# A change to a kernel

A Trainium2 kernel in raw Bass. Each change is traced through the code before it is run; then its result is given, and at the end why.

## The inputs

From the reference program:

~~~python
kernel_name = 'mk_perceiver_d2_seqx_r4_f1c90a'
~~~

The reference program's inputs, by name, type and shape:

~~~text
x: float32 [8, 64, 512]
ctx_1024: float32 [8, 1601, 256]
mask_BxS2_bf1: bool [8, 1601]
L0_xattn_Wq: float32 [512, 512]
L0_xattn_bq: float32 [512]
L0_xattn_Wk: float32 [256, 512]
L0_xattn_bk: float32 [512]
L0_xattn_Wv: float32 [256, 512]
L0_xattn_bv: float32 [512]
L0_xattn_Wkv_dca: float32 [256, 1024]
L0_xattn_bkv_dca: float32 [1024]
L0_xattn_qn_w: float32 [32]
L0_xattn_qn_b: float32 [32]
L0_xattn_kn_w: float32 [32]
L0_xattn_kn_b: float32 [32]
L0_xattn_kn_dca_w: float32 [32]
L0_xattn_kn_dca_b: float32 [32]
L0_xattn_Wo: float32 [512, 512]
L0_xattn_bo: float32 [512]
L0_attn_W_Q: float32 [16, 128, 512]
L0_attn_W_K: float32 [16, 128, 512]
L0_attn_W_V: float32 [16, 128, 512]
L0_attn_W_O: float32 [16, 512, 128]
L0_ffn_gate_w: float32 [8, 512]
L0_ffn_w_up: float32 [1408, 512]
L0_ffn_w_gate: float32 [1408, 512]
L0_ffn_w_down: float32 [512, 1408]
L0_ffn_up_A: float32 [8, 16, 512]
L0_ffn_up_B: float32 [8, 1408, 16]
L0_ffn_gate_A: float32 [8, 16, 512]
L0_ffn_gate_B: float32 [8, 1408, 16]
L0_ffn_down_A: float32 [8, 16, 1408]
L0_ffn_down_B: float32 [8, 512, 16]
L1_xattn_Wq: float32 [512, 2048]
L1_xattn_Wk: float32 [256, 1024]
L1_xattn_Wv: float32 [256, 1024]
L1_xattn_Wo: float32 [2048, 512]
L1_attn_w_qkv: float32 [2560, 512]
L1_attn_w_o: float32 [512, 2048]
L1_ffn_w_up: float32 [1024, 512]
L1_ffn_w_down: float32 [512, 1024]
~~~

## The kernel

This version passes the check below. Parts that the changes do not touch are left out, as marked.

~~~python
from contextlib import ExitStack
import numpy as np
import concourse.bass as bass
import concourse.mybir as mybir
F32 = mybir.dt.float32
F32R = mybir.dt.float32r
BF16 = mybir.dt.bfloat16
U8 = mybir.dt.uint8
U32 = mybir.dt.uint32
ALU = mybir.AluOpType
ACT = mybir.ActivationFunctionType
AX = mybir.AxisListType
P = 128
B, S, D = 8, 64, 512
T = B * S // P
DC = D // P
# ... lines 17 to 21 left out
LN_EPS = 1e-5
def spread(ap, n):
    return ap.unsqueeze(2).broadcast_to([ap.shape[0], ap.shape[1], n])
class Stage:
    held = []
    def __init__(self, nc, name):
        self.nc, self.name, self.stack = nc, name, ExitStack()
# ... lines 29 to 36 left out
    def sem(self, name):
        Stage.held.append(self.nc.alloc_semaphore(f"{self.name}_{name}"))
        return Stage.held[-1]
class Bank:
    def __init__(self, st, ps, index, uses):
        self.at, self.uses = ps[:, index, :], uses
        self.full, self.free = st.sem(f"full{index}"), st.sem(f"free{index}")
# ... lines 44 to 51 left out
class Schedule:
    def __init__(self, steps):
        self.steps, self.part, self.place, self.counts = steps, None, {}, {}
    def begin(self, part):
        self.part = part
    def add(self, name, bank):
# ... lines 58 to 61 left out
        bank, n = self.place[part, name]
# ... lines 63 to 65 left out
def split(v, hi, lo, exact):
    return v.tensor_tensor(lo, exact, hi.bitcast(F32), ALU.subtract)
# ... lines 68 to 71 left out
class Link:
    def __init__(self, st, name):
        self.sem, self.n = st.sem(name), 0
# ... lines 75 to 80 left out
def sequences(ap, t):
    return ap.rearrange("p k (s b r n) -> p k s b r n", b=2, r=2, n=S)[:, :, t // 2, :, t % 2, :]
class NormTranspose:
    def __init__(self, st, c, ps, banks=(0, 1), transposed=True, apart=False):
        self.c, self.ps, self.banks, self.transposed, self.apart = c, ps, banks, transposed, apart
        self.stats = st.sb("ln_stats", [P, T, 6])
        self.meanvar = st.sb("ln_meanvar", [P, T, 2])
        self.rstd = st.sb("ln_rstd", [P, T])
        self.stats_done = st.sem("ln_stats_done")
        self.meanvar_done = st.sem("ln_meanvar_done")
        self.rstd_done = st.sem("ln_rstd_done")
        self.xn_done = st.sem("ln_xn_done")
        self.flipped = st.sem("ln_flipped")
        self.xT_done = st.sem("ln_xT_done")
    def vector(self, v):
        c = self.c
        for t in range(T + 1):
            if t < T:
                v.bn_stats(self.stats[:, t, :], c.X[:, t, :]).then_inc(self.stats_done, 1)
            if t >= 1:
                v.wait_ge(self.stats_done, t)
                v.bn_aggr(self.meanvar[:, t - 1, :], self.stats[:, t - 1, :]).then_inc(self.meanvar_done, 1)
        for t in range(T):
            v.wait_ge(self.rstd_done, 2 * t + 2)
            v.tensor_scalar(c.xn[:, t, :], c.X[:, t, :], self.meanvar[:, t, 0:1], self.rstd[:, t:t + 1],
                            ALU.subtract, ALU.mult).then_inc(self.xn_done, 1)
    def gpsimd(self, g):
        for t in range(T):
            rstd = self.rstd[:, t:t + 1]
            g.wait_ge(self.meanvar_done, t + 1)
            g.tensor_scalar(rstd, self.meanvar[:, t, 1:2], LN_EPS, None, ALU.add).then_inc(self.rstd_done, 1)
            g.wait_ge(self.rstd_done, 2 * t + 1)
            g.tensor_tensor(rstd, rstd, self.c.minus_half[:, 0:1], ALU.pow).then_inc(self.rstd_done, 1)
    def tensor(self, pe):
        c = self.c
        for t in range(T):
            pe.wait_ge(self.xn_done, t + 1)
            if t >= 2:
                pe.wait_ge(self.xT_done, t - 1)
            for k in range(DC):
                mm = pe.transpose(self.ps[:, self.banks[t % 2], k * P:(k + 1) * P],
                                  c.xn[:, t, k * P:(k + 1) * P], c.ident[:, :])
            mm.then_inc(self.flipped, 1)
    def scalar(self, act):
        c = self.c
        for t in range(T):
            act.wait_ge(self.flipped, t + 1)
            src = self.ps[:, self.banks[t % 2], :].rearrange("p (k n) -> p k n", k=DC)
            if self.apart:
                act.activation(sequences(c.xT[:, :, :], t), src.rearrange("p k (b n) -> p k b n", b=2), ACT.Copy
# ... lines 131 to 136 stand in the diff
        with nc.Block() as block:
            @block.sync
            def _(sp):
                sp.dma_start(c.X[:, :, :], x.rearrange("b s d -> (b s) d").rearrange("(t p) d -> p t d", p=P)
                             ).then_inc(loaded, 16)
                sp.dma_start(c.ident[:, :], c.tables["identity"]).then_inc(loaded, 16)
# ... lines 143 to 155 left out
class SmallSoftmax:
    def __init__(self, st, scale, mask, groups=T, keys=P):
        self.scale, self.mask, self.groups, self.keys = scale, mask, groups, keys
        self.logits = [st.sb(f"logits{i}", [P, groups, keys]) for i in range(2)]
        self.probs = [st.sb(f"probs{i}", [P, groups, keys]) for i in range(2)]
        self.rowmax = st.sb("rowmax", [P, 2, groups])
        self.rowsum = st.sb("rowsum", [P, 2, groups])
        self.scores_ready = st.sem("scores_ready")
        self.masked = st.sem("masked")
        self.max_done = st.sem("max_done")
        self.shifted = st.sem("shifted")
        self.exp_done = st.sem("exp_done")
        self.sum_done = st.sem("sum_done")
        self.inverse_done = st.sem("inverse_done")
        self.probs_ready = st.sem("probs_ready")
        self.probs_flipped = st.sem("probs_flipped")
    def vector_before_exp(self, v, bank, par, n, released=None):
        L = self.logits[par]
# ... lines 174 to 179 left out
        v.tensor_reduce(self.rowmax[:, par, :], L[:, :, :], AX.X, ALU.max).then_inc(self.max_done, 1)
# ... lines 181 to 222 left out
        ps = st.psum()
# ... lines 224 to 242 left out
def x0_queries_and_side_keys(nc, c, d, ps, qT, wkv, bk, kn, ctxT, load_context):
    with Stage(nc, "x0a") as st:
        ln = NormTranspose(st, c, ps)
        exact = st.sb("exact", [P, CC, 2, 2, 8 * HD0])
        wq = st.sb("wq", [P, DC, D])
# ... lines 248 to 271 left out
        zeroed = st.sem("zeroed")
# ... lines 273 to 278 left out
        rstd = st.sem("rstd")
        normed = st.sem("normed")
        flipped = st.sem("flipped")
# ... lines 282 to 293 left out
        with nc.Block() as block:
            @block.sync
            def _(sp):
# ... lines 297 to 308 left out
                for j in range(4):
                    rows = slice(32 * j, 32 * j + 32)
# ... lines 311 to 317 left out
            def _(g):
                ln.gpsimd(g)
                for j in range(4):
                    rows = slice(32 * j, 32 * j + 32)
# ... lines 322 to 529 left out
def x0_main_attention(nc, c, d, ps, qT, wkv, bk, kn, ctxT, y, load_context, y_loaded, load_output):
    with Stage(nc, "x0b") as st:
# ... lines 532 to 590 left out
        zeroed, ready, prepared = st.sem("zeroed"), st.sem("ready"), st.sem("prepared")
        y_hi, y_done = st.sem("y_hi"), st.sem("y_done")
        k_done, sq_done, w_made, w_done, rstd_done = (st.sem("k_done"), st.sem("sq_done"), st.sem("w_made"),
                                                      st.sem("w_done"), st.sem("rstd_done"))
# ... lines 595 to 601 left out
        apart = st.sem("apart")
# ... lines 603 to 614 left out
        with nc.Block() as block:
# ... lines 616 to 800 left out
                steps(lambda e: deviations(0, e[1], e[2]) if e[0] == "T" else None, step)
            @block.vector
            def _(v):
# ... lines 804 to 845 left out
                def step(part, seq, n):
# ... lines 847 to 904 left out
                    if f is not None:
# ... lines 906 to 908 left out
                        for j in range(4):
                            rows = slice(32 * j, 32 * j + 32)
# ... lines 911 to 922 left out
            def _(act):
                def take(seq, e):
# ... lines 925 to 942 left out
                    if e[0] == "W":
                        _, half, j = e
                        rows = 32 * chunks[j][1]
# ... lines 946 to 970 left out
                def place_queries(seq, half):
                    for j in range(4):
                        rows = slice(32 * j, 32 * j + 32)
# ... lines 974 to 1001 left out
def x0_output(nc, c, d, ps, ctxT, wo, bo, wo_loaded):
    with Stage(nc, "x0c") as st:
        projected, biased = st.sem("projected"), st.sem("biased")
        with nc.Block() as block:
# ... lines 1006 to 1014 left out
            def _(v):
                v.wait_ge(wo_loaded, 32)
                for t in range(T):
                    v.tensor_tensor(c.X[:, t, :], c.X[:, t, :], bo[:, :], ALU.add).then_inc(biased, 1)
# ... lines 1019 to 1023 left out
def self_attention_0(nc, c, d):
    with Stage(nc, "a0") as st:
        ps = st.psum()
# ... lines 1027 to 1032 left out
        xT = split_pair("xT", [P, DC, B * S])
        zT = [split_pair(f"zT{u}", [P, 2, T // 2, P]) for u in range(2)]
        zeros = st.sb("zeros", [P, P], F32R)
        qk = [[st.sb(f"qk{u}{k}", [P, B * S]) for k in range(2)] for u in range(2)]
# ... lines 1037 to 1048 stand in the diff
        z_hi, z_done = st.sem("z_hi"), st.sem("z_done")
        projected, apart = st.sem("projected"), st.sem("apart")
# ... lines 1051 to 1053 left out
        def window(h, text):
            return [(h + {"W": 1, "N": -1, "F": -1, "V": -1, "O": -2}.get(w[0], 0), w[0], int(w[1:] or 0))
                    for w in text.split()]
        EVEN = "W0 P0 N W1 W2 P1 O F S V G"
        ODD = "W0 P0 N W1 P1 P2 P3 W2 O F S V G"
# ... lines 1059 to 1065 stand in the diff
            return window(0, EVEN) + window(1, "P0 N P1 P2 P3 O F S V G") + window(2, "N O F V") + window(3, "O")
        sched = Schedule(STEPS)
        for part in ("prologue", "body", "last"):
# ... lines 1069 to 1075 stand in the diff
                    fill += 2
        def wait_free(pe, part, i, name):
# ... lines 1078 to 1092 left out
        with nc.Block() as block:
# ... lines 1094 to 1113 left out
            def _(g):
                ln.gpsimd(g)
            @block.tensor
# ... lines 1117 to 1133 stand in the diff
                            second, second_done = wait_free(pe, part, i, (off, op, 1))
                        if op == "W" and k == 0:
                            pe.wait_ge(wn_loaded[u], 48 * nth + 48)
                        if op == "G":
                            pe.wait_ge(won_loaded[u], 16 * nth + 16)
                        if op in "WG":
                            for j in range(DC):
                                src = wn[u][k][:, j * P:(j + 1) * P] if op == "W" else won[u][:, j, :]
                                mm = pe.transpose(out[:, j * P:(j + 1) * P], src, c.ident[:, :])
                            mm.then_inc(done, 1)
                        if op == "P":
# ... lines 1145 to 1149 left out
                            else:
                                for n in range(2):
                                    rows = slice((2 * (k - 2) + n) * P, (2 * (k - 2) + n) * P + P)
# ... lines 1153 to 1173 left out
                        if op == "V":
                            wait_copied(pe, part, i, (off, "F", 0))
                            pe.wait_ge(v_done, nth + 1)
                            pe.sem_inc(apart, 1)
# ... lines 1178 to 1184 left out
                        if op == "O":
# ... lines 1186 to 1188 left out
                            for t in range(T):
                                mm = matmul3(pe, ps[:, 4 + t, :], [a[:, t % 2, t // 2, :] for a in zT[u]],
# ... lines 1191 to 1207 stand in the diff
                            sm.scalar_exp(act, u, h)
                            continue
                        src, done = wait_full(act, part, i, (off, op, k))
                        if op == "W":
                            hi = wvT[0][:, :, u, :] if k == 2 else wT[u][k][0][:, :, :]
                            act.activation(hi, src.rearrange("p (j e) -> p j e", j=DC), ACT.Copy).then_inc(wT_hi, 1)
                        if op == "G":
# ... lines 1215 to 1234 left out
            def _(v):
                for sem in free:
# ... lines 1237 to 1249 stand in the diff
                                v.wait_ge(z_hi, 2 * h + (r + 1))
                                split(v, *[a[:, r, :, :].rearrange("p s n -> p (s n)") for a in zT[u]], src[:, 0:T * S]
# ... lines 1252 to 1255 left out
                        if op in "WG":
# ... lines 1257 to 1264 left out
                            split(v, hi, lo, src).then_inc(done, 1)
                            wait_copied(v, part, i, (off, op, k))
                            v.sem_inc(wT_done if op == "W" else wo_done, 1)
# ... lines 1268 to 1281 left out
        ps = st.psum()
# ... lines 1283 to 1289 left out
def ffn_routing(nc, c, d, ps, cb, mk, a0, ad, bdT):
    with Stage(nc, "fr") as st:
        ln = NormTranspose(st, c, ps)
# ... lines 1293 to 1424 left out
def ffn_hidden(nc, c, d, ps, cb, mk, a0, ad, bdT):
    with Stage(nc, "fh") as st:
# ... lines 1427 to 1435 left out
        xT = split_pair("xT", [P, DC, B * S])
# ... lines 1437 to 1439 left out
        both = [st.sb(f"both{u}", [P, B * S]) for u in range(2)]
        mixed = split_pair("mixed", [P, HT, B * S])
        low = [st.sb(f"low{s}", [P, B * S]) for s in range(2)]
        zeros = st.sb("zeros", [P, P])
        loaded = [st.sem(f"loaded{u}") for u in range(2)]
        loaded_d = [st.sem(f"loaded_d{u}") for u in range(2)]
        x_hi, x_done = st.sem("x_hi"), st.sem("x_done")
        w_hi, w_done = st.sem("w_hi"), st.sem("w_done")
# ... lines 1448 to 1454 left out
        zeroed = st.sem("zeroed")
        apart = st.sem("apart")
# ... lines 1457 to 1459 left out
        U, G, LOW = ps[:, 2, :], ps[:, 3, :], (ps[:, 4, :], ps[:, 5, :])
        def window(off, text):
            return [(off + {"W": 1, "w": 1, "L": 1, "l": 1, "A": -1}.get(w[0], 0), w[0], int(w[1:] or 0))
                    for w in text.split()]
# ... lines 1464 to 1473 left out
        for part in ("prologue", "body", "last"):
# ... lines 1475 to 1498 left out
        with nc.Block() as block:
            @block.sync
            def _(sp):
                def load(u, m):
                    rows = bass.ds(m * P, P)
# ... lines 1504 to 1621 left out
            def _(v):
# ... lines 1623 to 1631 left out
                def body(part, i, first):
                    for off, op, k in plan(part):
                        u, h = (off + 1) % 2, first + off
                        if op in "wld":
# ... lines 1636 to 1647 left out
                            v.sem_inc(wd_done if op == "d" else w_done, 1)
                        if op == "G":
                            v.wait_ge(silu_done, 2 * h + k + 3)
                            v.wait_ge(g_ready, 2 * h + k + 1)
                            v.tensor_tensor(prod[k], silu[k], G, ALU.mult).then_inc(prod_done, 1)
                            v.wait_ge(prod_done, 2 * h + k + 3)
                            v.tensor_tensor(ch[u][k], prod[k], cb[k][:, :], ALU.mult).then_inc(ch_done, 1)
                            if k == 1:
                                v.wait_ge(ch_done, 2 * h + 2)
                                if part != "prologue":
                                    v.wait_ge(mixed_done, h)
                                    v.sem_inc(apart, 1)
# ... lines 1660 to 1665 left out
                ins.then_inc(zeroed, 1)
                v.wait_ge(zeroed, 2)
                v.tensor_tensor(low[0][:, :], low[0][:, :], low[1][:, :], ALU.add).then_inc(low_done, 1)
# ... lines 1669 to 1671 left out
H1, HD1, KV1 = 16, 128, 8
# ... lines 1673 to 1676 left out
def cross_attention_1(nc, c, d):
    with Stage(nc, "x1") as st:
        ps = st.psum()
# ... lines 1680 to 1691 left out
                sp.dma_start(y[0:TAIL1, FULL, :], row[FULL * P:KEYS]).then_inc(y_loaded[j], 16)
        x1_queries(nc, c, d, ps, qz, wkT, mask8, load_context, mask_loaded)
# ... lines 1694 to 1718 stand in the diff
                for b in range(B):
                    keys = d["mask_BxS2_bf1"][b:b + 1, :]
                    sp.dma_start(mask8[KT * b:KT * b + FULL, :], keys[:, 0:FULL * P].rearrange("a (t p) -> (a t) p", p=P)
                                 ).then_inc(mask_loaded, 16)
                    sp.dma_start(mask8[KT * b + FULL:KT * b + KT, 0:TAIL1], keys[:, FULL * P:KEYS]).then_inc(mask_loaded, 16)
# ... lines 1724 to 1732 stand in the diff
                    for m in range(2):
                        for k in range(CC):
# ... lines 1735 to 1745 stand in the diff
                    mm.then_inc(q_banks[h % 2].full, 1)
            @block.scalar
# ... lines 1748 to 1779 stand in the diff
    with Stage(nc, "x1b") as st:
        LIFE, LAG_SUB, LAG_HI, LAG_LO, LAG_PV = 17, 14, 15, 16, 17
        SLOTS = LIFE + 1
        COLS = H1 * S // 2
        yv = [st.sb(f"yv{i}", [P, KT, DKV], F32R) for i in range(2)]
        yT = [st.sb(f"yT{i}", [P, CC, KEYS], F32R) for i in range(2)]
        qy = [st.sb(f"qy{i}", [P, CC, H1 * S], F32R) for i in range(2)]
# ... lines 1787 to 1789 left out
        py = st.sb("py", [P, CC, COLS])
# ... lines 1791 to 1831 left out
        apart = st.sem("apart")
# ... lines 1833 to 2114 left out
def x1_output(nc, c, d, ps, zT):
    with Stage(nc, "x1c") as st:
        G = 2
        split_pair = lambda name, shape: [st.sb(f"{name}{i}", shape, F32R) for i in ("hi", "lo")]
        wo = [st.sb(f"wo{i}", [P, G, D]) for i in range(H1 // G)]
        w2 = [split_pair(f"w{u}", [P, G, D]) for u in range(2)]
        z2 = [split_pair(f"z{u}", [P, G, B * S]) for u in range(2)]
        loaded, projected = [st.sem(f"loaded{i}") for i in range(H1 // G)], st.sem("projected")
        w_hi, z_hi, w_done, z_done = st.sem("w_hi"), st.sem("z_hi"), st.sem("w_done"), st.sem("z_done")
        used = st.sem("used")
        with nc.Block() as block:
# ... lines 2126 to 2145 left out
            def _(act):
                for i in range(H1 // G):
                    if i >= 2:
                        act.wait_ge(used, i - 1)
                    act.activation(z2[i % 2][0][:, :, :], zT[:, G * i:G * i + G, :], ACT.Copy).then_inc(z_hi, 1)
                    act.wait_ge(loaded[i], 16)
                    act.activation(w2[i % 2][0][:, :, :], wo[i][:, :, :], ACT.Copy).then_inc(w_hi, 1)
            @block.vector
            def _(v):
                for i in range(H1 // G):
                    v.wait_ge(z_hi, i + 1)
                    split(v, z2[i % 2][0][:, :, :], z2[i % 2][1][:, :, :], zT[:, G * i:G * i + G, :]).then_inc(z_done, 1)
                    v.wait_ge(w_hi, i + 1)
                    split(v, w2[i % 2][0][:, :, :], w2[i % 2][1][:, :, :], wo[i][:, :, :]).then_inc(w_done, 1)
# ... lines 2160 to 2162 left out
HR, KVR, HDR = 32, 4, 64
PAIRSR = HR // KVR // 2
def self_attention_1(nc, c, d, load_after, gpsimd_after, scalar_after):
    with Stage(nc, "a1") as st:
        ps = st.psum()
# ... lines 2168 to 2175 left out
        xT = split_pair("xT", [P, DC, B * S])
        zT = [split_pair(f"zT{u}", [P, 2, T // 2, P]) for u in range(2)]
        zeros = st.sb("zeros", [P, P], F32R)
# ... lines 2179 to 2183 left out
        qT = [st.sb(f"qT{i}", [P, B * S]) for i in range(2)]
        kT = st.sb("kT", [P, B * S])
# ... lines 2186 to 2197 stand in the diff
        z_hi, z_done = st.sem("z_hi"), st.sem("z_done")
        v_done = st.sem("v_done")
# ... lines 2200 to 2202 left out
        apart = st.sem("apart")
# ... lines 2204 to 2206 left out
        def window(off, text):
            return [(off + {"W": 1, "Q": 1, "A": 1, "F": -1, "V": -1, "O": -2}.get(w[0], 0), w[0], int(w[1:] or 0))
                    for w in text.split()]
        HEAD = "W R0 F0 F1 O G S Q N V C"
        INNER = "W R0 F0 F1 O G S Q N V"
        TAIL = "W R0 A0 F0 F1 O G A1 S"
        PAIRS = KVR * PAIRSR
# ... lines 2214 to 2226 stand in the diff
            fill = 0
            for entry in plan(part):
                for name in fills(*entry):
                    sched.add(name, fill % 4)
                    fill += 1
                if part == "body" and entry in ((2, "B", 0), (1, "Q", 0), (3, "Q", 0)):
# ... lines 2233 to 2253 left out
        with nc.Block() as block:
            @block.sync
            def _(sp):
# ... lines 2257 to 2266 left out
                def reload(u, m):
                    sp.wait_ge(wT_done, m - 1)
                    sp.sem_inc(apart, 1)
                    load_query(u, m)
                    sp.wait_ge(wo_done, m - 1)
                    sp.sem_inc(apart, 1)
# ... lines 2273 to 2275 left out
                for dst, src in ((turn, c.tables["turn"]), (cosine, c.tables["cosine"]), (sine, c.tables["sine"])):
                    sp.dma_start(dst[:, :], src).then_inc(tables_loaded, 16)
                for b in range(2):
                    sp.dma_start(causal[S * b:S * b + S, :], c.tables["causal"][S * b:S * b + S, S * b:S * b + S]
                                 ).then_inc(tables_loaded, 16)
# ... lines 2281 to 2283 left out
                with sp.Fori(0, KVR - 1) as g:
                    sp.wait_ge(kv_done, 2 * g + 2)
                    sp.sem_inc(apart, 1)
# ... lines 2287 to 2293 left out
            def _(g_):
                ln.gpsimd(g_)
                g_.wait_ge(tables_loaded, 80)
                def body(part, i, first):
                    for off, op, k in plan(part):
# ... lines 2299 to 2305 left out
                        g_.sem_inc(apart, 1)
                        g_.tensor_tensor(straight[k][:, :], src[:, :], cosine[:, :], ALU.mult).then_inc(straight_done, 1)
                steps(g_, body)
                gpsimd_after(g_)
            @block.tensor
# ... lines 2311 to 2324 stand in the diff
                        nth = (PAIRSR // 2 * i if part != "prologue" else -2) + (1 + off // 2)
# ... lines 2326 to 2331 stand in the diff
                            for j in range(DC):
                                mm = pe.transpose(out[:, j * P:(j + 1) * P], wn[u][:, j * P:(j + 1) * P], c.ident[:, :])
                            mm.then_inc(done, 1)
                        if op == "G":
                            pe.wait_ge(won_loaded[u], 16 * nth + 16)
                            pe.sem_inc(apart, 1)
                            for j in range(DC):
                                mm = pe.transpose(out[:, j * P:(j + 1) * P], won[u][:, j, :], c.ident[:, :])
                            mm.then_inc(done, 1)
                        if op == "A":
                            if k == 0:
                                pe.wait_ge(kv_loaded, 32 * g + 32)
                            pe.sem_inc(apart, 1)
                            for j in range(DC):
                                mm = pe.transpose(out[:, j * HDR:(j + 1) * HDR], wkvn[k][:, j * P:(j + 1) * P],
                                                  c.ident[0:HDR, 0:HDR])
# ... lines 2348 to 2353 stand in the diff
                                pe.wait_ge(wT_done, m + 1)
                                w = [a[:, :].rearrange("p (j e) -> p j e", j=DC) for a in wT[u]]
                            for j in range(DC):
                                mm = matmul3(pe, out, [a[:, j, :] for a in w], [a[:, j, :] for a in xT],
# ... lines 2358 to 2363 stand in the diff
                                for j in range(DC):
                                    mm = pe.matmul(out[:, n * HDR:(n + 1) * HDR], c.xT[:, j, n * P:(n + 1) * P],
# ... lines 2366 to 2370 left out
                        if op == "S":
# ... lines 2372 to 2374 left out
                            for t in range(T):
                                for half in range(2):
                                    rows = slice(HDR * half, HDR * half + HDR)
# ... lines 2378 to 2383 left out
                        if op == "F":
                            pe.wait_ge(sm.probs_ready, 2 * m + k + 1)
                            pe.sem_inc(apart, 1)
# ... lines 2387 to 2390 left out
                        if op == "V":
# ... lines 2392 to 2396 left out
                            pe.sem_inc(apart, 1)
# ... lines 2398 to 2406 left out
                        if op == "O":
# ... lines 2408 to 2410 left out
                            for t in range(T):
                                mm = matmul3(pe, ps[:, 4 + t, :], [a[:, t % 2, t // 2, :] for a in zT[u]],
# ... lines 2413 to 2430 stand in the diff
                                sm.scalar_exp(act, half, 2 * m + half)
                            continue
                        if op == "V":
# ... lines 2434 to 2464 left out
            def _(v):
                for sem in (*free, rotated):
# ... lines 2467 to 2479 stand in the diff
                                v.wait_ge(z_hi, 2 * m + (r + 1))
                                split(v, *[a[:, r, :, :].rearrange("p s n -> p (s n)") for a in zT[u]], src[:, 0:T * S]
# ... lines 2482 to 2485 left out
                        if op in "WG":
# ... lines 2487 to 2489 left out
                            split(v, hi[:, :], lo[:, :], src).then_inc(done, 1)
                            wait_copied(v, part, i, (off, op, k))
                            v.sem_inc(lo_done, 1)
                        if op == "A":
                            if k == 0:
# ... lines 2495 to 2498 left out
                                split(v, wkT[0][:, :, 1, :], wkT[1][:, :, 1, :], both).then_inc(done, 1)
                            wait_copied(v, part, i, (off, op, k))
                            v.sem_inc(kv_done, 1)
                        if op == "R":
# ... lines 2503 to 2505 left out
                            v.tensor_tensor(crossed[:, :], src, sine[:, :], ALU.mult).then_inc(done, 1)
# ... lines 2507 to 2556 left out
def ternary_ffn(nc, c, d, wn, signed, wsum, loaded, signs_done, sums_done, low):
    with Stage(nc, "tf") as st:
        ps = st.psum()
        wq = [st.sb(f"wq{k}", [P, 4096], BF16) for k in range(2)]
# ... lines 2561 to 2565 left out
        xT = [st.sb(f"xT{i}", [P, DC, B * S], F32R) for i in ("hi", "lo")]
# ... lines 2567 to 2572 left out
        ln = NormTranspose(st, c, ps)
# ... lines 2574 to 2576 left out
        x_hi, x_done = st.sem("x_hi"), st.sem("x_done")
# ... lines 2578 to 2582 left out
        W, Y = ps[:, 2:4, :], ps[:, 6:8, :]
        both = lambda ap: ap.rearrange("p a n -> p (a n)")
# ... lines 2585 to 2588 left out
        with nc.Block() as block:
            @block.gpsimd
            def _(g):
                ln.gpsimd(g)
                for t in range(T):
                    rows = slice(t * P, (t + 1) * P)
# ... lines 2595 to 2675 left out
            def _(act):
# ... lines 2677 to 2683 left out
                def high(n):
                    t, down = items[n]
                    if down:
                        for o in range(2):
                            act.wait_ge(h_flipped, 2 * t + o + 1)
                            if t >= 1:
                                act.wait_ge(walsh_full, items.index((t - 1, 1)) + 1)
                            act.activation(both(hT[0][:, 4 * o:4 * o + 4, :]), ps[:, o, :], ACT.Copy).then_inc(h_hi, 1)
# ... lines 2692 to 2806 left out
    def __init__(self, sb, tables):
        self.X = sb("X", [P, T, D])
        self.xn = sb("xn", [P, T, D])
        self.xT = sb("xT", [P, DC, B * S])
        self.ident = sb("ident", [P, P])
        self.minus_half = sb("minus_half", [P, 16])
        self.tables = tables
# ... lines 2814 to 2843 left out
~~~

## The check

Each version is built for the chip and then run in the instruction-level simulator with its race detector on. The run must end, and the outputs must be finite and agree with the reference within bounds. A version can fail by a data race, a semaphore race, a deadlock, NaN or inf, wrong values, a read of memory that it has not written, or a refusal by the build. The simulator fills memory that was never written with NaN and refuses most reads of bytes that still belong to an earlier tile.

## Change 1, to the kernel above

~~~diff
--- before.py
+++ after.py
@@ -131,6 +131,53 @@
                                ).then_inc(self.xT_done, 1)
             else:
                 act.activation(c.xT[:, :, t * P:(t + 1) * P], src, ACT.Copy).then_inc(self.xT_done, 1)
+class NormSplit(NormTranspose):
+    def __init__(self, st, c, ps, banks, xT, apart=False):
+        super().__init__(st, c, ps, banks, apart=apart)
+        self.xT, self.x_hi, self.x_done = xT, st.sem("ln_x_hi"), st.sem("ln_x_done")
+    def turned(self, t):
+        src = self.ps[:, self.banks[t], :]
+        return src.rearrange("p (k b n) -> p k b n", k=DC, b=2) if self.apart else src.rearrange("p (k n) -> p k n", k=DC)
+    def tile(self, ap, t):
+        return sequences(ap[:, :, :], t) if self.apart else ap[:, :, t * P:(t + 1) * P]
+    def vector(self, v):
+        c = self.c
+        for t in range(T + 1):
+            if t < T:
+                v.bn_stats(self.stats[:, t, :], c.X[:, t, :]).then_inc(self.stats_done, 1)
+            if t >= 1:
+                v.wait_ge(self.stats_done, t)
+                v.bn_aggr(self.meanvar[:, t - 1, :], self.stats[:, t - 1, :]).then_inc(self.meanvar_done, 1)
+        for t in range(T):
+            v.wait_ge(self.rstd_done, t // 2 * 2 + 2)
+            v.tensor_scalar(c.xn[:, t, :], c.X[:, t, :], self.meanvar[:, t, 0:1], self.rstd[:, t:t + 1],
+                            ALU.subtract, ALU.mult).then_inc(self.xn_done, 1)
+    def gpsimd(self, g):
+        for h in range(T // 2):
+            rstd = self.rstd[:, 2 * h:2 * h + 2]
+            g.wait_ge(self.meanvar_done, 2 * h + 2)
+            g.tensor_scalar(rstd, self.meanvar[:, 2 * h:2 * h + 2, 1], LN_EPS, None, ALU.add).then_inc(self.rstd_done, 1)
+            g.wait_ge(self.rstd_done, 2 * h + 1)
+            g.tensor_tensor(rstd, rstd, self.c.minus_half[:, 0:2], ALU.pow).then_inc(self.rstd_done, 1)
+    def tensor(self, pe):
+        c = self.c
+        for t in range(T):
+            pe.wait_ge(self.xn_done, t + 1)
+            for k in range(DC):
+                mm = pe.transpose(self.ps[:, self.banks[t], k * P:(k + 1) * P], c.xn[:, t, k * P:(k + 1) * P], c.ident[:, :])
+            mm.then_inc(self.flipped, 1)
+    def scalar(self, act):
+        for t in range(T):
+            act.wait_ge(self.flipped, t + 1)
+            act.activation(self.tile(self.xT[0], t), self.turned(t), ACT.Copy).then_inc(self.x_hi, 1)
+    def scalar_exact(self, act):
+        for t in range(T):
+            act.wait_ge(self.x_done, t + 1)
+            act.activation(self.tile(self.c.xT, t), self.turned(t), ACT.Copy).then_inc(self.xT_done, 1)
+    def vector_low(self, v):
+        for t in range(T):
+            v.wait_ge(self.x_hi, t + 1)
+            split(v, self.tile(self.xT[0], t), self.tile(self.xT[1], t), self.turned(t)).then_inc(self.x_done, 1)
 def load_x(nc, c, x):
     with Stage(nc, "load") as st:
         loaded = st.sem("loaded")
@@ -1037,12 +1084,11 @@
         vn = st.sb("vn", [P, T, 2, P])
         pT = [st.sb(f"pT{u}", [P, T * S]) for u in range(2)]
         causal = st.sb("causal", [P, S])
-        ln = NormTranspose(st, c, ps, apart=True)
+        ln = NormSplit(st, c, ps, (4, 5, 6, 7), xT, apart=True)
         sm = SmallSoftmax(st, HDA ** -0.5, causal[:, :].unsqueeze(1).broadcast_to([P, T, S]), keys=S)
         wn_loaded = [st.sem(f"wn_loaded{u}") for u in range(2)]
         won_loaded = [st.sem(f"won_loaded{u}") for u in range(2)]
         mask_loaded, zeroed = st.sem("mask_loaded"), st.sem("zeroed")
-        x_hi, x_done = st.sem("x_hi"), st.sem("x_done")
         wT_hi, wT_done = st.sem("wT_hi"), st.sem("wT_done")
         wo_hi, wo_done = st.sem("wo_hi"), st.sem("wo_done")
         v_done = st.sem("v_done")
@@ -1059,7 +1105,7 @@
         STEPS = HA // 2 - 2
         def plan(part):
             if part == "prologue":
-                return ([(0, "W", k) for k in range(3)] + window(0, "W0 P0 W1 W2 P1 G S")
+                return ([(0, "W", 0), (0, "L", 0), (0, "W", 1), (0, "W", 2)] + window(0, "W0 P0 W1 W2 P1 G S")
                         + window(1, "W0 P0 N W1 P1 P2 P3 W2 F S V G"))
             if part == "body":
                 return window(0, EVEN) + window(1, ODD)
@@ -1069,7 +1115,7 @@
             sched.begin(part)
             fill = 0
             for h, op, k in plan(part):
-                for n in range({"N": 0, "O": 0, "V": 2}.get(op, 1)):
+                for n in range({"L": 0, "N": 0, "O": 0, "V": 2}.get(op, 1)):
                     sched.add((h, op, k + n), fill % 4)
                     fill += 1
                 if part == "body" and (op, k) == ("P", 3):
@@ -1117,17 +1163,13 @@
             def _(pe):
                 pe.sem_inc(sm.probs_flipped, 2)
                 pe.sem_inc(sm.masked, 2)
-                ln.tensor(pe)
-                pe.wait_ge(ln.xT_done, T)
-                pe.wait_ge(x_done, T)
-                pe.wait_ge(zeroed, 1)
-                for t in range(T):
-                    pe.matmul(ps[:, 4 + t, :], zeros[:, :], xT[0][:, 0, :], start=True, stop=False,
-                              skip_group_check=True)
                 def body(part, i, first):
                     for off, op, k in plan(part):
                         u, h = off % 2, first + off
                         nth = (i if part != "prologue" else -1) + (1 + off // 2)
+                        if op == "L":
+                            ln.tensor(pe)
+                            pe.wait_ge(ln.x_done, T)
                         if op in "WGPSFV":
                             out, done = wait_free(pe, part, i, (off, op, k))
                         if op == "V":
@@ -1191,17 +1233,19 @@
                                              [a[:, :] for a in woT[u]], start=False, stop=final, skip_group_check=True)
                                 if final:
                                     mm.then_inc(projected, 1)
+                    if part == "prologue":
+                        pe.wait_ge(zeroed, 1)
+                        for t in range(T):
+                            pe.matmul(ps[:, 4 + t, :], zeros[:, :], xT[0][:, 0, :], start=True, stop=False,
+                                      skip_group_check=True)
                 steps(pe, body)
             @block.scalar
             def _(act):
-                ln.scalar(act)
-                for t in range(T):
-                    act.wait_ge(ln.xT_done, t + 1)
-                    act.activation(sequences(xT[0][:, :, :], t), sequences(c.xT[:, :, :], t), ACT.Copy
-                                   ).then_inc(x_hi, 1)
                 def body(part, i, first):
                     for off, op, k in plan(part):
                         u, h = off % 2, first + off
+                        if op == "L":
+                            ln.scalar(act)
                         if op not in "WGPFVS":
                             continue
                         if op == "S":
@@ -1237,13 +1281,12 @@
                     v.sem_inc(sem, 1)
                 v.memset(zeros[:, :].bitcast(F32), 0.0).then_inc(zeroed, 1)
                 ln.vector(v)
-                for t in range(T):
-                    v.wait_ge(x_hi, t + 1)
-                    split(v, *[sequences(a[:, :, :], t) for a in (*xT, c.xT)]).then_inc(x_done, 1)
                 v.wait_ge(mask_loaded, 32)
                 def body(part, i, first):
                     for off, op, k in plan(part):
                         u, h = off % 2, first + off
+                        if op == "L":
+                            ln.vector_low(v)
                         if op == "V":
                             for r in range(2):
                                 src, done = wait_full(v, part, i, (off, op, r))
@@ -1694,25 +1737,27 @@
         x1_attention(nc, c, d, ps, qz, wkT, y, mask8, load_context, y_loaded, mask_loaded)
         x1_output(nc, c, d, ps, qz)
 def x1_queries(nc, c, d, ps, qz, wkT, mask8, load_context, mask_loaded):
+    PARTS = H1 // 2
     with Stage(nc, "x1a") as st:
-        ln = NormTranspose(st, c, ps)
         wq = st.sb("wq", [P, DC, H1 * HD1])
         w2 = [st.sb(f"wq{i}", [P, DC, H1 * HD1], F32R) for i in ("hi", "lo")]
         xT = [st.sb(f"xT{i}", [P, DC, B * S], F32R) for i in ("hi", "lo")]
+        ln = NormSplit(st, c, ps, (0, 1, 6, 7), xT)
         wk = st.sb("wk", [P, CC, KV1 * HD1])
-        w_hi, w_done, x_hi, x_done = st.sem("w_hi"), st.sem("w_done"), st.sem("x_hi"), st.sem("x_done")
-        wq_loaded, wk_loaded = [st.sem(f"wq_loaded{i}") for i in range(4)], st.sem("wk_loaded")
+        w_hi, w_done, first_done = st.sem("w_hi"), st.sem("w_done"), st.sem("first_done")
+        wq_loaded, wk_loaded = [st.sem(f"wq_loaded{i}") for i in range(PARTS)], st.sem("wk_loaded")
         mask_cleared = st.sem("mask_cleared")
-        part = lambda i: slice(i * H1 * HD1 // 4, (i + 1) * H1 * HD1 // 4)
+        part = lambda i: slice(i * H1 * HD1 // PARTS, (i + 1) * H1 * HD1 // PARTS)
         flips = [Bank(st, ps, 2 + i, 0) for i in range(2)]
         q_banks = [Bank(st, ps, 4 + i, 0) for i in range(2)]
         with nc.Block() as block:
             @block.sync
             def _(sp):
-                sp.dma_start(wk[:, :, :], d["L1_xattn_Wk"].rearrange("(c p) n -> p c n", p=P)).then_inc(wk_loaded, 16)
-                for i in range(4):
+                for i in range(PARTS):
                     sp.dma_start(wq[:, :, part(i)], d["L1_xattn_Wq"][:, part(i)].rearrange("(c p) n -> p c n", p=P)
                                  ).then_inc(wq_loaded[i], 16)
+                    if i == 0:
+                        sp.dma_start(wk[:, :, :], d["L1_xattn_Wk"].rearrange("(c p) n -> p c n", p=P)).then_inc(wk_loaded, 16)
                 for j in range(len(QUADS1)):
                     load_context(sp, d["ctx_1024"][0], j)
                 sp.wait_ge(mask_cleared, 1)
@@ -1724,9 +1769,12 @@
             @block.gpsimd
             def _(g):
                 ln.gpsimd(g)
+                g.wait_ge(w_hi, 1)
+                split(g, w2[0][:, :, part(0)], w2[1][:, :, part(0)], wq[:, :, part(0)]).then_inc(first_done, 1)
                 g.memset(mask8[:, :], 0).then_inc(mask_cleared, 1)
             @block.tensor
             def _(pe):
+                ln.tensor(pe)
                 pe.wait_ge(wk_loaded, 16)
                 for f in range(KV1 // 2):
                     out = flips[f % 2].wait_free(pe, 0, f // 2)
@@ -1735,11 +1783,13 @@
                             mm = pe.transpose(out[:, (2 * m + k) * P:(2 * m + k + 1) * P],
                                               wk[:, k, (2 * f + m) * P:(2 * f + m + 1) * P], c.ident[:, :])
                     mm.then_inc(flips[f % 2].full, 1)
-                ln.tensor(pe)
-                pe.wait_ge(x_done, T)
+                pe.wait_ge(ln.x_done, T)
                 for h in range(H1):
                     out = q_banks[h % 2].wait_free(pe, 0, h // 2)
-                    pe.wait_ge(w_done, h // (H1 // 4) + 1)
+                    if h < 2:
+                        pe.wait_ge(first_done, 1)
+                    else:
+                        pe.wait_ge(w_done, h // 2)
                     for j in range(DC):
                         mm = matmul3(pe, out, [a[:, j, h * P:(h + 1) * P] for a in w2], [a[:, j, :] for a in xT],
                                      start=(j == 0), stop=(j == DC - 1))
@@ -1748,32 +1798,26 @@
             def _(act):
                 for bank in (*flips, *q_banks):
                     act.sem_inc(bank.free, 1)
+                def high(i):
+                    act.wait_ge(wq_loaded[i], 16)
+                    act.activation(w2[0][:, :, part(i)], wq[:, :, part(i)], ACT.Copy).then_inc(w_hi, 1)
+                high(0)
+                ln.scalar(act)
+                high(1)
                 for f in range(KV1 // 2):
                     src = flips[f % 2].wait_full(act, 0, f // 2)
                     act.activation(wkT[:, 2 * f:2 * f + 2, :].rearrange("p m n -> p (m n)"), src, ACT.Copy
                                    ).then_inc(flips[f % 2].free, 1)
-                ln.scalar(act)
-                for t in range(T):
-                    act.wait_ge(ln.xT_done, t + 1)
-                    act.activation(xT[0][:, :, t * P:(t + 1) * P], c.xT[:, :, t * P:(t + 1) * P], ACT.Copy
-                                   ).then_inc(x_hi, 1)
-                def high(i):
-                    act.wait_ge(wq_loaded[i], 16)
-                    act.activation(w2[0][:, :, part(i)], wq[:, :, part(i)], ACT.Copy).then_inc(w_hi, 1)
-                high(0)
                 for h in range(H1):
-                    if h % 4 == 1 and h < H1 - 4:
-                        high(h // 4 + 1)
+                    if h % 2 == 0 and h < H1 - 4:
+                        high(h // 2 + 2)
                     src = q_banks[h % 2].wait_full(act, 0, h // 2)
                     act.activation(qz[:, h, :], src, ACT.Copy).then_inc(q_banks[h % 2].free, 1)
             @block.vector
             def _(v):
                 ln.vector(v)
-                for t in range(T):
-                    rows = slice(t * P, (t + 1) * P)
-                    v.wait_ge(x_hi, t + 1)
-                    split(v, xT[0][:, :, rows], xT[1][:, :, rows], c.xT[:, :, rows]).then_inc(x_done, 1)
-                for i in range(4):
+                ln.vector_low(v)
+                for i in range(1, PARTS):
                     v.wait_ge(w_hi, i + 1)
                     split(v, w2[0][:, :, part(i)], w2[1][:, :, part(i)], wq[:, :, part(i)]).then_inc(w_done, 1)
 def x1_attention(nc, c, d, ps, qz, wkT, y, mask8, load_context, y_loaded, mask_loaded):
@@ -2186,12 +2230,11 @@
         vn = st.sb("vn", [P, T * HDR])
         pT = [st.sb(f"pT{u}", [P, T * S]) for u in range(2)]
         causal = st.sb("causal", [P, S])
-        ln = NormTranspose(st, c, ps, apart=True)
+        ln = NormSplit(st, c, ps, (4, 5, 6, 7), xT, apart=True)
         sm = SmallSoftmax(st, HDR ** -0.5, causal[:, :].unsqueeze(1).broadcast_to([P, T, S]), keys=S)
         wn_loaded = [st.sem(f"wn_loaded{u}") for u in range(2)]
         won_loaded = [st.sem(f"won_loaded{u}") for u in range(2)]
         kv_loaded, tables_loaded, zeroed = st.sem("kv_loaded"), st.sem("tables_loaded"), st.sem("zeroed")
-        x_hi, x_done = st.sem("x_hi"), st.sem("x_done")
         wT_hi, wT_done = st.sem("wT_hi"), st.sem("wT_done")
         wo_hi, wo_done = st.sem("wo_hi"), st.sem("wo_done")
         kv_hi, kv_done = st.sem("kv_hi"), st.sem("kv_done")
@@ -2214,13 +2257,13 @@
         STEPS = KVR - 1
         def plan(part):
             if part == "prologue":
-                return (window(1, "A0 A1 W") + window(2, "B") + window(1, "Q") + window(2, "R1 W R0 G S C Q N")
+                return (window(1, "A0 L A1 W X") + window(2, "B") + window(1, "Q") + window(2, "R1 W R0 G S C Q N")
                         + window(3, "W R0 F0 F1 G S Q N V"))
             if part == "body":
                 return (window(0, INNER) + window(1, TAIL) + window(2, "B") + window(1, "Q N") + window(2, "R1")
                         + window(1, "V") + window(2, HEAD) + window(3, INNER))
             return window(0, INNER) + window(1, "R0 F0 F1 O G S N V") + window(2, "F0 F1 O V") + window(3, "O")
-        fills = lambda off, op, k: [] if op in "NO" else [(off, op, 0), (off, op, 1)] if op in "SV" else [(off, op, k)]
+        fills = lambda off, op, k: [] if op in "LXNO" else [(off, op, 0), (off, op, 1)] if op in "SV" else [(off, op, k)]
         sched = Schedule(STEPS)
         for part in ("prologue", "body", "last"):
             sched.begin(part)
@@ -2311,14 +2354,6 @@
             def _(pe):
                 pe.sem_inc(sm.probs_flipped, 2)
                 pe.sem_inc(sm.masked, 2)
-                ln.tensor(pe)
-                pe.wait_ge(ln.xT_done, T)
-                pe.wait_ge(x_done, T)
-                pe.wait_ge(zeroed, 1)
-                pe.wait_ge(tables_loaded, 80)
-                for t in range(T):
-                    pe.matmul(ps[:, 4 + t, :], zeros[:, :], xT[0][:, 0, :], start=True, stop=False,
-                              skip_group_check=True)
                 def body(part, i, first):
                     for off, op, k in plan(part):
                         u, m, g = off % 2, first + off, head_no(part, i, off)
@@ -2326,6 +2361,9 @@
                         outs = [wait_free(pe, part, i, name) for name in fills(off, op, k)]
                         if outs:
                             out, done = outs[0]
+                        if op == "L":
+                            ln.tensor(pe)
+                            pe.wait_ge(tables_loaded, 80)
                         if op == "W":
                             pe.wait_ge(wn_loaded[u], 16 * nth + 16)
                             pe.sem_inc(apart, 1)
@@ -2348,6 +2386,8 @@
                             mm.then_inc(done, 1)
                         if op in "BQ":
                             if op == "B":
+                                if part == "prologue":
+                                    pe.wait_ge(ln.x_done, T)
                                 pe.wait_ge(kv_done, 2 * g + 1)
                                 w = [a[:, :, :, :].rearrange("p j t n -> p j (t n)") for a in wkT]
                             else:
@@ -2358,6 +2398,8 @@
                                              start=(j == 0), stop=(j == DC - 1))
                             mm.then_inc(done, 1)
                         if op == "C":
+                            if part == "prologue":
+                                pe.wait_ge(ln.xT_done, T)
                             pe.wait_ge(kv_done, 2 * g + 2)
                             pe.sem_inc(apart, 1)
                             for n in range(T):
@@ -2413,18 +2455,22 @@
                                              [a[:, :] for a in woT[u]], start=False, stop=final, skip_group_check=True)
                                 if final:
                                     mm.then_inc(projected, 1)
+                    if part == "prologue":
+                        pe.wait_ge(zeroed, 1)
+                        for t in range(T):
+                            pe.matmul(ps[:, 4 + t, :], zeros[:, :], xT[0][:, 0, :], start=True, stop=False,
+                                      skip_group_check=True)
                 steps(pe, body)
             @block.scalar
             def _(act):
-                ln.scalar(act)
-                for t in range(T):
-                    act.wait_ge(ln.xT_done, t + 1)
-                    act.activation(sequences(xT[0][:, :, :], t), sequences(c.xT[:, :, :], t), ACT.Copy
-                                   ).then_inc(x_hi, 1)
                 def body(part, i, first):
                     for off, op, k in plan(part):
                         u, m, g = off % 2, first + off, head_no(part, i, off)
-                        if op in "NOR":
+                        if op == "L":
+                            ln.scalar(act)
+                        if op == "X":
+                            ln.scalar_exact(act)
+                        if op in "LXNOR":
                             continue
                         if op == "S":
                             for half in range(2):
@@ -2467,13 +2513,12 @@
                     v.sem_inc(sem, 1)
                 v.memset(zeros[:, :].bitcast(F32), 0.0).then_inc(zeroed, 1)
                 ln.vector(v)
-                for t in range(T):
-                    v.wait_ge(x_hi, t + 1)
-                    split(v, *[sequences(a[:, :, :], t) for a in (*xT, c.xT)]).then_inc(x_done, 1)
-                v.wait_ge(tables_loaded, 80)
                 def body(part, i, first):
                     for off, op, k in plan(part):
                         u, m, g = off % 2, first + off, head_no(part, i, off)
+                        if op == "L":
+                            ln.vector_low(v)
+                            v.wait_ge(tables_loaded, 80)
                         if op == "V":
                             for r in range(2):
                                 src, done = wait_full(v, part, i, (off, op, r))
~~~

### Trace

1. The diff, hunk by hunk:
 - New class `NormSplit`: four banks, semaphores `ln_x_hi` and `ln_x_done`, paired `rstd`; hi and lo are made straight from PSUM.
 - `self_attention_0`, setup: `ln` on banks 4 to 7; local `x_hi` and `x_done` are removed.
 - `self_attention_0`, plan: an `L` entry after the first `W0`, with 0 fills.
 - `self_attention_0`, tensor, scalar, vector: the up-front norm moves to `L` (on vector only the low split does); zero matmuls into `ps[:, 4 + t, :]` move to the end of the prologue.
 - `x1_queries`: `ln` on banks 0, 1, 6, 7; eight `wq` parts of 256 columns; `first_done`, made by gpsimd; new order on tensor and scalar.
 - `self_attention_1`: the same as a0, with `L` and `X`; `X` writes `c.xT` from PSUM; waits are added at `B` and `C`.

2. Paired statistics. T = 8·64/128 = 4, so h is 0 and 1. For h=0: `g.wait_ge(self.meanvar_done, 2 * h + 2)` waits for 2, the add raises `rstd_done` to 1, the wait for 1 passes, and the pow raises it to 2. For h=1: wait 4, count 3, wait 3, count 4. Vector waits `t // 2 * 2 + 2`, which is 2, 2, 4, 4. Each tile's rstd and (through gpsimd) meanvar are finished. The operands are [128,2]; `minus_half` is [128,16], so `[:, 0:2]` is inside it. All are in SBUF, so gpsimd may read them. Counts agree.

3. PSUM handling in `NormSplit`. Could two engines meet in one bank? Tensor writes bank `banks[t]` once, with no reuse, so dropping the old `xT_done` wait loses nothing. Scalar reads after `flipped` reaches t+1, vector after `x_hi` reaches t+1, and `scalar_exact` after `x_done` reaches t+1. Within one bank the order is tensor, scalar, vector, scalar, each step by a completion semaphore. While vector reads bank t, scalar is at t+1 or, later, at t-1. The Trainium skill's PSUM page makes even two reads in one bank a collision, and these waits exclude that.

4. Shapes. With `apart`, `sequences(ap, t)` gives [128,4,2,64], and `turned` gives the same from `(k b n)` with 4·2·64 = 512. Without it, both are [128,4,128]. The four t cover s = t//2 and r = t%2, so all 512 columns of `xT[0]` and `xT[1]` are written. `split` has one PSUM input (the exact value) and one SBUF input (`hi`), which VectorE allows; lo goes to SBUF.

5. `self_attention_0` schedule. The list without `L` is W0, W1, W2 and then the old windows, and `"L": 0` adds no fill, so banks and counts are unchanged. Fills use `fill % 4`, banks 0 to 3, apart from the norm's 4 to 7. Tensor: W0, then `ln.tensor(pe)`, then `x_done` 4. Scalar: W0 copy, then `ln.scalar`. Vector: `ln.vector` before the body, then the W0 split, then `vector_low`. Is there a cycle? W0 needs `wn_loaded`, `free` (raised at vector's start) and scalar's copy; none needs the norm. `mask_loaded` is a load. Tensor's norm needs `xn_done`, raised before vector enters the body. No cycle is seen in the printed lines.

6. Zero matmuls in a0. Does any `O` precede them? The prologue windows hold `W0 P0 W1 W2 P1 G S` and `W0 P0 N W1 P1 P2 P3 W2 F S V G`: no `O`. The body's first `O` comes later on the same tensor queue, and matmuls run in order. Readers of banks 4 to 7 are finished since tensor took `x_done` 4 at `L`, and vector's increments follow scalar's `x_hi`. `zeroed` is waited for. The first `P0` also comes after `L`, so `xT` is complete.

7. `c.xT` in a0 is no longer written. Does some line read it? The `P` lines for k≥2 are partly left out. The printed code stores V weights as `wvT[0]`, a hi part, in line with matmul3 on the split `xT`; the deciding line is unseen and not guessed at. This stays a small residue.

8. `x1_queries`, part counts. PARTS = 8 and a part is 2048/8 = 256 columns, two heads. Scalar calls `high(0)`, `high(1)`, then at h = 0, 2, ..., 10 `high(h // 2 + 2)`, which is 2 to 7: all eight once. Vector's loop 1 to 7 waits `w_hi` 2 to 8 and raises `w_done` to 7. Tensor at h=2,3 waits 1 (part 1), h=8 waits 4 (part 4), h=14,15 waits 7 (part 7). Heads 0 and 1 wait `first_done`, from gpsimd after `w_hi` 1. Hi and lo are both ordered before the matmul.

9. `x1_queries`, deadlock. Scalar: `high(0)` needs a load; `ln.scalar` needs `flipped`, from tensor's first work; `high(1)` needs a load; then flips. Tensor: norm, flips (free raised at scalar's start), `x_done`, heads. Head 14 needs `high(7)`, issued at scalar's h=10 ahead of that head's wait. Vector's `vector_low` needs only `x_hi`. Gpsimd's split needs `high(0)`, and `mask_cleared` follows it; sync issues every `wq` load before it waits for that. It closes.

10. `x1_queries`, legality and banks. Gpsimd's split reads `wq` and `w2[0]` and writes `w2[1]`, all SBUF; no PSUM. The Trainium skill's GPSIMD page gives two-input elementwise work as slower there, not refused. The output keeps the F32R tile type. Part 0 is touched by no vector instruction, as vector starts at 1. Norm banks 0, 1, 6, 7 miss flips 2, 3 and queries 4, 5. Each `wq_loaded[i]` receives one load of 16.

11. `self_attention_1` schedule. The prologue becomes A0, L, A1, W, X, then B, Q and the rest. `fills` returns [] for `L` and `X`, so placement is unchanged. Scalar skips both after acting. Vector's other printed branches test `WG`, `A`, `R`, `V` and none matches `L` or `X`. Gpsimd's filter is left out.

12. `self_attention_1` order. Scalar at `X` waits `x_done`, which vector raises at its `L`, after its A0. A0 needs tensor's A0 and scalar's A0, both before `L`. Tensor at `B` waits `x_done` 4, and at `C` waits `xT_done` 4 before reading `c.xT`. `C` is in the prologue (`R1 W R0 G S C Q N`), so the end-of-prologue zero matmuls come after scalar's last exact read of bank 7. No prologue `O` exists there either. Tensor and vector take `tables_loaded` 80 at `L`, before any `R` or softmax.

13. Weighing. No order, count or shape fails in the printed lines. The riskiest access is the zero matmul into banks 4 to 7 of a1 after three reads of each bank; `pe.wait_ge(ln.xT_done, T)` at the prologue's `C` closes it. Residual risk lies in left-out lines, such as a read of `c.xT` in a0 or a filter meeting `L`. The forecast is that the version passes.

Verdict before the run: it passes the check (chance of passing: 86 in 100).

### Result

The version passed the check. It also gave the right result on a Trainium2 chip.

## Why change 1 passed

A near version failed with a data race:

~~~text
PsumBankConflict: PSUM bank conflict (core 0): Activation READ(a1_ps) and the earlier DVE READ(a1_ps) both use PSUM bank 4, partitions 0-31, and nothing orders them: the earlier instruction is DVE instruction #2259 and engine Activation is only synchronized with DVE instructions through #2256.
Prior Instruction I-24901 : DVE TensorTensor wait:S[a1_ln_x_hi]>=1 out=[dt.float32r@a1_xTlo_set:[[2048, 128], [512, 4], [128, 2], [1, 64]]] in=[dt.float32@a1_ps_set+2048:[[4096, 128], [1, 512]], dt.float32@a1_xThi_set:[[2048, 128], [512, 4], [128, 2], [1, 64]]] op=AluOpType.subtract  update:S[a1_ln_x_done]++1
[cut]
~~~

From that version to this one:

~~~diff
--- before.py
+++ after.py
@@ -173,5 +173,5 @@
     def scalar_exact(self, act):
         for t in range(T):
-            act.wait_ge(self.flipped, t + 1)
+            act.wait_ge(self.x_done, t + 1)
             act.activation(self.tile(self.c.xT, t), self.turned(t), ACT.Copy).then_inc(self.xT_done, 1)
     def vector_low(self, v):
~~~

Scalar's `X` step in `self_attention_1` is the place most easily broken. Vector's `split` in `vector_low` and Scalar's exact copy in `scalar_exact` both read the norm's PSUM banks 4 to 7. Both are reads, so no data dependency orders them. The Trainium skill's PSUM page says two engines may not access one bank and quadrant at once, reads against reads included; the message agrees.

The line that keeps it right is `act.wait_ge(self.x_done, t + 1)`. `x_done` is incremented by Vector's `split` itself, so the copy of tile t starts only after that tile's `split` has completed.

The near version had `act.wait_ge(self.flipped, t + 1)`. `flipped` is raised by the transposes, and Scalar had already waited on those values in `ln.scalar`, so the wait added no order against Vector. The message names an Activation read of `a1_ps` and Vector's subtract on `a1_ln_x_hi` for bank 4, which is tile 0, with Scalar synchronized only through DVE #2256 while the subtract is #2259. That wait is the only line that differs.

The later zero matmuls are ordered separately: Tensor waits `ln.xT_done` for T at the prologue's `C`.

The trace in hindsight. The forecast was right. Step 3 decided it: it follows each bank from Tensor to Scalar, Vector and Scalar by completion counts and names reads against reads as a collision.

One remark in step 3 is false: "scalar is at t+1 or, later, at t-1". In `ln.scalar` Scalar waits only for `flipped`, so it may be at tile 3 while Vector reads tile 0; in `scalar_exact` it may be at any tile below t. The banks still differ.

Step 13 ranks the zero matmuls as riskiest; the near version's failure lay in `scalar_exact`. Steps 7 and 11 left unseen lines open: a read of `c.xT` in a0 and Gpsimd's filter. The passing runs show neither made this version fail.

To carry over. When a change makes two engines read the same data in one PSUM bank directly, check that the later reader is ordered after the earlier reader's completion, as here by a wait on its own completion count, since a wait on the bank's producer alone does not order these two reads.
